# A change to a kernel

A Trainium2 kernel in raw Bass. Each change is traced through the code before it is run; then its result is given, and at the end why.

## The inputs

From the reference program:

~~~python
kernel_name = 'mk_flamingo_gated_d1_seqx_r8_66e871'
~~~

The reference program's inputs, by name, type and shape:

~~~text
x: float32 [8, 256, 128]
ctx_1024: float32 [8, 64, 128]
g_xattn: float32 [1]
g_ffn: float32 [1]
L0_xattn_Wq: float32 [128, 128]
L0_xattn_bq: float32 [128]
L0_xattn_Wk: float32 [128, 128]
L0_xattn_bk: float32 [128]
L0_xattn_Wv: float32 [128, 128]
L0_xattn_bv: float32 [128]
L0_xattn_Wo: float32 [128, 128]
L0_xattn_bo: float32 [128]
L0_ffn_w_router: float32 [128, 8]
L0_ffn_w1: float32 [8, 128, 512]
L0_ffn_b1: float32 [8, 512]
L0_ffn_w2: float32 [8, 512, 128]
L0_ffn_b2: float32 [8, 128]
~~~

## The kernel

This version passes the check below. Parts that the changes do not touch are left out, as marked.

~~~python
import concourse.bass as bass
import numpy as np
from concourse import mybir
from contextlib import ExitStack
F32 = mybir.dt.float32
BF16 = mybir.dt.bfloat16
I32 = mybir.dt.int32
U32 = mybir.dt.uint32
ALU = mybir.AluOpType
ACT = mybir.ActivationFunctionType
AX = mybir.AxisListType
P = 128
B, S, D = 8, 256, 128
N = 64
HEADS = 16
HD = D // HEADS
TOPK = 32
E_N = 8
F = 512
FC = F // P
TILES = B * S // P
PAIRS = HEADS // 2
# ... lines 23 to 26 left out
HN = N // 2
HALF = TOPK // 2
DROPPED = P * HEADS * (N - TOPK)
EPS = 1e-5
CHUNKS = 2
CT = TILES // CHUNKS
UNITS = CT + E_N - 1
RING = 4
WW = 2 * F + FC + D
C_ID, C_HM, C_IOTA = 0, 128, 144
C_EDGE = C_IOTA + E_N
C_UPTO = C_EDGE + CT
# ... lines 39 to 45 stand in the diff
    with ctx:
        def sb(name, shape, dt=F32):
            return ctx.enter_context(nc.sbuf_tensor(name, shape, dt))
        def ps(name, shape):
            return ctx.enter_context(nc.psum_tensor(name, shape, F32))
        def sem(name):
            return ctx.enter_context(nc.semaphore(name))
        x_all = sb("x_all", [P, TILES, D])
        const = sb("const", [P, C_W])
        ident = const[:, C_ID:C_ID + P]
        head_mask = const[:, C_HM:C_HM + HEADS]
        iota8 = const[:, C_IOTA:C_IOTA + E_N]
        edges = const[:, C_EDGE:C_EDGE + CT]
# ... lines 59 to 67 left out
        wr = sb("wr", [P, E_N])
        ctx_t = sb("ctx_t", [P, B, 2, N])
# ... lines 70 to 74 left out
        tg = sb("tg", [P, 2])
        k_t = sb("k_t", [P, B, N])
        kb = sb("kb", [P, B, HEADS, N])
        vb = sb("vb", [P, B, PAIRS, VW])
        stats = sb("stats", [P, 2, 6])
        mv = sb("mv", [P, 2, 2])
        rstd = sb("rstd", [P, 2, 3])
# ... lines 82 to 84 left out
        s_sb = sb("s_sb", [P, 2, HEADS, N])
        hi = sb("hi", [P, HEADS, HN])
        pairs = sb("pairs", [P, 2 * HEADS, HN])
        rest = sb("rest", [P, 2 * HEADS, HN])
        ranks = sb("ranks", [P, 2 * HEADS, HALF])
        cross = sb("cross", [P, HEADS, HALF])
        limit = sb("limit", [P, HEADS])
        row_max = sb("row_max", [P, 2, HEADS])
        z_sb = sb("z_sb", [P, 2, PAIRS, P])
        drop = sb("drop", [P, 2, HEADS, N], BF16)
        drop_copy = sb("drop_copy", [P, HEADS * N], BF16)
        count = sb("count", [P, 1])
        count_all = sb("count_all", [1, 1], I32)
        work = sb("work", [P, HEADS, N])
        work8 = sb("work8", [P, HEADS, 8])
        drop_id = sb("drop_id", [P, P], BF16)
        p_t = sb("p_t", [P, PAIRS, P])
        rden = sb("rden", [P, HEADS])
        cn = sb("cn", [P, D])
        c_t = sb("c_t", [P, P])
        x1_all = sb("x1_all", [P, TILES, D])
        stats2 = sb("stats2", [P, 6])
        mv2 = sb("mv2", [P, 2])
        rstd2 = sb("rstd2", [P, 3])
        xn2 = sb("xn2", [P, 2, D])
        xn2_all = sb("xn2_all", [P, TILES, D])
        xn2_t = sb("xn2_t", [P, P])
        top8 = sb("top8", [P, 8])
        idx8 = sb("idx8", [P, 8], U32)
        idxf = sb("idxf", [P, 1])
        dl = sb("dl", [P, 8])
        el = sb("el", [P, 8])
        esum = sb("esum", [P, 1])
        share = sb("share", [P, 1])
        share_all = sb("share_all", [P, TILES])
        chosen = sb("chosen", [P, TILES, E_N], BF16)
        before = sb("before", [P, P], BF16)
        ones_bf = sb("ones_bf", [P, P], BF16)
        full = sb("full", [P, E_N, CT])
# ... lines 124 to 127 left out
        place = sb("place", [P, CT, E_N])
        place_own = sb("place_own", [P, CT, E_N])
        slot_f = sb("slot_f", [P, CT])
        slot = sb("slot", [P, CHUNKS, CT], U32)
# ... lines 132 to 140 left out
        y_back = sb("y_back", [P, CHUNKS, CT, D])
        o_sb = sb("o_sb", [P, CHUNKS, CT, D])
        ps_s = ps("ps_s", [P, HEADS, N])
# ... lines 144 to 147 left out
        ps_rank = ps_y01[0][:, D:D + CT * E_N].rearrange("p (t e) -> p t e", e=E_N)
        ps_total = ps_y01[0][:, D + CT * E_N:D + (CT + 1) * E_N]
# ... lines 150 to 153 left out
        ps_c = ps_x2 = ps_att[:, 144:272]
        ps_o = ps_att[:, 272:400]
        ps_l = ps_att[:, 400:408]
# ... lines 157 to 162 left out
        st1_raw, st1, var1, rsq1, r1 = sem("st1_raw"), sem("st1"), sem("var1"), sem("rsq1"), sem("r1")
        xn_ready, xt_mm, xt_ready, q_mm, q_ready = sem("xn_ready"), sem("xt_mm"), sem("xt_ready"), sem("q_mm"), sem("q_ready")
        s_mm, s_ready = sem("s_mm"), sem("s_ready")
        paired, max_ready, negated = sem("paired"), sem("max_ready"), sem("negated")
        found, removed = sem("found"), sem("removed")
        crossed, limit_ready, drop_ready, z_ready = sem("crossed"), sem("limit_ready"), sem("drop_ready"), sem("z_ready")
        count_ready, count_mm, count_read, drop_ok = sem("count_ready"), sem("count_mm"), sem("count_read"), sem("drop_ok")
        drop_id_set, p_mm, pt_ready = sem("drop_id_set"), sem("p_mm"), sem("pt_ready")
        pv_mm, rden_ready, cn_ready, c_mm, ct_ready, o_mm = sem("pv_mm"), sem("rden_ready"), sem("cn_ready"), sem("c_mm"), sem("ct_ready"), sem("o_mm")
        x1_ready = sem("x1_ready")
        st2_raw, st2, var2, rsq2, r2 = sem("st2_raw"), sem("st2"), sem("var2"), sem("rsq2"), sem("r2")
        xn2_kept = sem("xn2_kept")
        xn2_ready, x2_mm, x2_ready, l_mm = sem("xn2_ready"), sem("x2_mm"), sem("x2_ready"), sem("l_mm")
        top_ready, dl_ready, el_ready, idx_ready = sem("top_ready"), sem("dl_ready"), sem("el_ready"), sem("idx_ready")
        share_a, idxf_ready, share_ready, chosen_ready = sem("share_a"), sem("idxf_ready"), sem("share_ready"), sem("chosen_ready")
# ... lines 178 to 191 left out
        def run(step_of, first, last):
            def go(eng):
                def peeled(k):
                    j = 2 * (k - FIRST_UNITS)
                    js = range(j, UNITS if k == TILES else j + 2) if FIRST_UNITS <= k <= TILES else ()
                    step_of(k, k % 2, k, k // 2, [Unit(0, j, j % RING, j // RING) for j in js])
                k = first
                for a, b in LOOPS:
                    for k in range(k, min(a, last)):
                        peeled(k)
                    with eng.Fori(a // 2, b // 2) as i:
                        for par in range(2):
                            slots = range(2 * par, 2 * par + 2) if a >= FIRST_UNITS else ()
                            step_of(i * 2 + par, par, None, i,
                                    [Unit(0, i * 4 - 2 * FIRST_UNITS + u, u, i - FIRST_UNITS // 2) for u in slots])
                    k = b
                for k in range(k, last):
                    peeled(k)
            return go
# ... lines 211 to 217 left out
        def has(k, lag):
            return k is None or 0 <= k - lag < TILES
        def later(k, lag, n):
            return k is None or k - lag >= n
        @block.sync
        def _(sp):
# ... lines 224 to 227 left out
            sp.dma_start(x_all[:, 2:TILES, :], t["x"][:, 2:TILES, :]).then_inc(x_rest, 16)
            sp.wait_ge(zeros_set, 1)
            for ch in range(CHUNKS):
                sp.dma_start(t["xs"][ch].rearrange("(j p) d -> p j d", p=P),
                             zeros[:].unsqueeze(1).to_broadcast([P, UNITS, D])).then_inc(cleared, 16)
            def load(u):
                e = sp.value_load(expert[0:1, u.chunk, bass.ds(u.j, 1)], min_val=0, max_val=E_N - 1)
                sp.dma_start(w_ring[:, u.slot, :], t["w"][bass.ds(e, 1), :, :].rearrange("a p n -> (a p) n")
                             ).then_inc(w_in[u.slot], 16)
                sp.dma_start(xs_ring[:, u.slot, :], t["xs"][u.chunk][bass.ds(u.j * P, P), :]).then_inc(xs_in[u.slot], 16)
            def store_then_load(u, more):
                sp.wait_ge(y_ready, u.n + 3)
                sp.dma_start(t["ys"][u.chunk][bass.ds(u.j * P, P), :],
                             y_all[:, bass.ds(u.j, 1), :].rearrange("p a d -> p (a d)")).then_inc(y_out, 16)
                if more:
                    load(Unit(u.chunk, u.j + RING, u.slot, 0))
            def first_loads(ch):
                sp.wait_ge(expert_ready, ch + 1)
                sp.wait_ge(scattered, 16 * CT * (ch + 1))
# ... lines 247 to 249 left out
            with sp.Fori(LOOPS[1][0] // 2, LOOPS[1][1] // 2) as i:
                for u in range(RING):
                    store_then_load(Unit(0, i * RING - 2 * FIRST_UNITS + u, u, 0), True)
            for j in range(2 * (LOOPS[1][1] - FIRST_UNITS), UNITS):
# ... lines 254 to 261 left out
            for ch in range(CHUNKS):
                for tt in range(CT):
                    sp.wait_ge(out_ready, ch * CT + tt + 1)
                    sp.dma_start(t["out"][:, ch * CT + tt, :], o_sb[:, ch, tt, :]).then_inc(stored, 16)
            sp.wait_ge(stored, 16 * TILES)
        @block.gpsimd
        def _(pool):
# ... lines 269 to 280 left out
            def rsqrt(st_sem, var_sem, rsq_sem, r_sem, mv_, r_, n):
                pool.wait_ge(st_sem, n + 1)
                pool.nop(nofuse=True)
                nc.gpsimd.tensor_scalar(r_[:, 2:3], mv_[:, 1:2], EPS, None, ALU.add).then_inc(var_sem, 1)
                pool.wait_ge(var_sem, n + 1)
                nc.gpsimd.tensor_tensor(r_[:, 0:1], r_[:, 2:3], half_neg[:], ALU.pow).then_inc(rsq_sem, 1)
                pool.wait_ge(rsq_sem, n + 1)
                pool.nop(nofuse=True)
                nc.gpsimd.tensor_scalar(r_[:, 1:2], mv_[:, 0:1], r_[:, 0:1], -1.0, ALU.mult, ALU.mult).then_inc(r_sem, 1)
            def spread_keys(b):
                nc.gpsimd.tensor_tensor(kb[:, b, :, :], k_t[:, b, :].unsqueeze(1).to_broadcast([P, HEADS, N]),
                                        head_mask.unsqueeze(2).to_broadcast([P, HEADS, N]),
                                        ALU.mult).then_inc(kb_ready, 1)
            def scatter(ch):
                pool.wait_ge(cleared, 16 * CHUNKS)
                pool.wait_ge(slot_ready, ch + 1)
                pool.wait_ge(xn2_kept, CT * (ch + 1))
                for tt in range(CT):
                    nc.gpsimd.indirect_dma_start(
                        t["xs"][ch], bass.IndirectOffsetOnAxis(slot[:, ch, tt:tt + 1], 0),
                        xn2_all[:, ch * CT + tt, :], None).then_inc(scattered, 16)
            def gather(ch):
                pool.wait_ge(y_out, 16 * UNITS * (ch + 1))
                for tt in range(CT):
                    nc.gpsimd.indirect_dma_start(
# ... lines 306 to 319 stand in the diff
                        pool.wait_ge(p_mm, k - 1)
# ... lines 321 to 332 stand in the diff
        @block.scalar
        def _(act):
            act.dma_start(wk[:], t["wk"]).then_inc(w_kv, 16)
            act.dma_start(ctx_t[:], t["ctx"]).then_inc(w_kv, 16)
            act.dma_start(bk[:], t["bk"]).then_inc(w_kv, 16)
            act.dma_start(wv[:], t["wv"]).then_inc(w_kv, 16)
            act.dma_start(bv_row[:], t["bv"]).then_inc(w_kv, 16)
            act.dma_start(gates[:], t["gates"]).then_inc(w_late, 16)
            act.dma_start(wo[:], t["wo"]).then_inc(w_late, 16)
            act.dma_start(bo_row[:], t["bo"]).then_inc(w_late, 16)
            act.dma_start(wr[:], t["wr"]).then_inc(w_late, 16)
            for free_two in (xs_ready, h_ready, y_ready):
                act.sem_inc(free_two, 2)
            def norm(xin, r_, out, r_sem, n, out_sem):
                act.wait_ge(r_sem, n + 1)
                nc.scalar.activation(out, xin, ACT.Identity, scale=r_[:, 0:1], bias=r_[:, 1:2]).then_inc(out_sem, 1)
            def unit_rows(u):
                act.wait_ge(xs_mm, u.n + 1)
                act.wait_ge(h_mm, u.n + 1)
                nc.scalar.activation(xs_t[:, u.slot % 2, :], ps_xs, ACT.Copy).then_inc(xs_ready, 1)
            def unit_hidden(u):
                act.wait_ge(h_mm, u.n + 3)
                act.wait_ge(y_mm, u.n + 1)
                for c in range(FC):
                    last = nc.scalar.activation(h_t[:, u.slot % 2, c, :], ps_h[u.slot % 2][:, c, :], ACT.Relu,
                                                bias=w_ring[:, u.slot, 2 * F + c:2 * F + c + 1])
                last.then_inc(h_ready, 1)
            def unit_out(u):
                act.wait_ge(y_mm, u.n + 3)
                nc.scalar.activation(y_all[:, bass.ds(u.j, 1), :].rearrange("p a d -> p (a d)"), ps_y[u.slot % 2], ACT.Copy
# ... lines 363 to 379 stand in the diff
                        act.wait_ge(pv_mm, k - 1)
                    nc.scalar.activation(p_t[:], ps_p, ACT.Exp, scale=SCALE).then_inc(pt_ready, 1)
                if u[1]:
                    unit_rows(u[1])
                if has(kk, -1):
                    act.wait_ge(s_mm, k + 2)
                    if later(kk, -1, 2):
# ... lines 387 to 399 stand in the diff
                    unit_rows(u[2])
                    unit_hidden(u[2])
                if u[1]:
# ... lines 403 to 416 stand in the diff
                    nc.scalar.activation(xn_t[:, par, :], ps_xt, ACT.Copy).then_inc(xt_ready, 1)
                    if kk == -2:
# ... lines 419 to 430 stand in the diff
                    for hh in range(2):
                        rows = slice(64 * hh, 64 * hh + 64)
                        src = ps_p[rows, :, :].rearrange("p b (j h d) -> p b j h d", h=2, d=HD)[:, :, :, hh, :]
                        nc.scalar.activation(vb[rows, :, :, hh * HD:hh * HD + HD], src, ACT.Copy).then_inc(v_ready, 1)
                    act.wait_ge(w_late, 64)
                    nc.scalar.activation(tg[:], gates[:], ACT.Tanh).then_inc(gate_ready, 1)
# ... lines 437 to 443 stand in the diff
                unit_hidden(u)
                unit_out(u)
            second_chunk(act, unit)
        @block.vector
        def _(dve):
            def find(k, r, side):
                src = rest if r else pairs
                for g in range(side * HEADS, side * HEADS + HEADS):
                    last = nc.vector.max(ranks[:, g, 8 * r:8 * r + 8], src[:, g, :])
                last.then_inc(found, 1)
            def remove(k, side):
                dve.wait_ge(found, 4 * k + 1 + side)
                dve.nop(nofuse=True)
                for g in range(side * HEADS, side * HEADS + HEADS):
                    last = nc.vector.match_replace(rest[:, g, :], ranks[:, g, 0:8], pairs[:, g, :], NEG)
                last.then_inc(removed, 1)
            def drop_exactly(par):
                dve.drain()
                nc.vector.tensor_copy(work[:], s_sb[:, par])
                with dve.Fori(0, TOPK // 8):
                    dve.drain()
                    for h in range(HEADS):
                        nc.vector.max(work8[:, h, :], work[:, h, :])
                    dve.drain()
                    for h in range(HEADS):
                        nc.vector.match_replace(work[:, h, :], work8[:, h, :], work[:, h, :], NEG)
                dve.drain()
                nc.vector.tensor_scalar(drop[:, par], work[:], NEG, None, ALU.is_gt)
                dve.drain()
            def check_ties(k, par, kk):
                if not has(kk, 1):
                    return
                nxt = (par + 1) % 2
                dve.wait_ge(count_mm, k)
                nc.vector.tensor_copy(count_all[:], ps_count).then_inc(count_read, 1)
                dve.wait_ge(count_read, k)
                dve.nop(nofuse=True)
                dve.reg_load(left_out, count_all[:])
                with dve.If_ne(left_out, DROPPED):
                    drop_exactly(nxt)
                dve.drain().then_inc(drop_ok, 1)
            def dispatch(ch):
                p0 = 10 * ch + 1
                dve.wait_ge(rank_mm, ch + 1)
                nc.vector.tensor_tensor(full[:], ps_total.unsqueeze(2).to_broadcast([P, E_N, CT]),
                                        edges.unsqueeze(1).to_broadcast([P, E_N, CT]), ALU.is_gt).then_inc(plan, 1)
                dve.wait_ge(plan, p0)
                nc.vector.tensor_reduce(n_units[:], full[:], AX.X, ALU.add).then_inc(plan, 1)
                dve.wait_ge(plan, p0 + 1)
                nc.vector.tensor_tensor(upto[:], n_units[:].unsqueeze(1).to_broadcast([P, E_N, E_N]),
                                        upto_mask.rearrange("p (a b) -> p a b", b=E_N), ALU.mult).then_inc(plan, 1)
                dve.wait_ge(plan, p0 + 2)
                nc.vector.tensor_reduce(last_unit[:], upto[:], AX.X, ALU.add).then_inc(plan, 1)
                dve.wait_ge(plan, p0 + 3)
                nc.vector.tensor_tensor(first_unit[:], last_unit[:], n_units[:], ALU.subtract).then_inc(plan, 1)
                dve.wait_ge(plan, p0 + 4)
                nc.vector.scalar_tensor_tensor(place[:], first_unit[:].unsqueeze(1).to_broadcast([P, CT, E_N]), float(P),
                                               ps_rank, ALU.mult, ALU.add).then_inc(plan, 1)
                dve.wait_ge(plan, p0 + 5)
                nc.vector.tensor_tensor(place_own[:], place[:], chosen[:, ch * CT:ch * CT + CT, :], ALU.mult).then_inc(plan, 1)
                dve.wait_ge(plan, p0 + 6)
                nc.vector.tensor_reduce(slot_f[:], place_own[:], AX.X, ALU.add).then_inc(plan, 1)
                nc.vector.tensor_tensor(past[:], last_unit[0:1, :].unsqueeze(1).to_broadcast([1, UNITS, E_N]),
                                        unit_no[0:1, :].unsqueeze(2).to_broadcast([1, UNITS, E_N]), ALU.is_le).then_inc(plan, 1)
                dve.wait_ge(plan, p0 + 7)
                nc.vector.tensor_copy(slot[:, ch, :], slot_f[:]).then_inc(slot_ready, 1)
                dve.wait_ge(plan, p0 + 8)
                nc.vector.tensor_reduce(expert_f[:], past[:], AX.X, ALU.add).then_inc(plan, 1)
                dve.wait_ge(plan, p0 + 9)
                nc.vector.tensor_scalar(expert[:, ch, :], expert_f[:], float(E_N - 1), None, ALU.min).then_inc(expert_ready, 1)
            def combine(ch):
                for tt in range(CT):
                    tile = ch * CT + tt
                    if tt == 0:
                        dve.wait_ge(y_in, 16 * CT * (ch + 1))
                    nc.vector.scalar_tensor_tensor(o_sb[:, ch, tt, :], y_back[:, ch, tt, :], share_all[:, tile:tile + 1],
# ... lines 520 to 541 stand in the diff
                    if kk == 0:
                        dve.wait_ge(x_rest, 16)
                    if later(kk, -2, 2):
                        dve.wait_ge(r1, k + 1)
                    nc.vector.bn_stats(stats[:, par, :], x_all[:, bass.ds(k + 2, 1), :].rearrange("p a d -> p (a d)")
                                       ).then_inc(st1_raw, 1)
                    dve.wait_ge(st1_raw, k + 3)
# ... lines 549 to 558 stand in the diff
                    nc.vector.reciprocal(rden[:].rearrange("p (j h) -> p j h", h=2), den).then_inc(rden_ready, 1)
                    dve.wait_ge(rden_ready, k)
                    nc.vector.tensor_tensor(cn[:].rearrange("p (j h d) -> p j h d", h=2, d=HD),
# ... lines 562 to 569 stand in the diff
                        dve.wait_ge(gate_ready, 1)
                    x1 = x1_all[:, bass.ds(k - 1, 1), :].rearrange("p a d -> p (a d)")
# ... lines 572 to 577 stand in the diff
                    dve.wait_ge(st2_raw, k)
                    if later(kk, 1, 1):
# ... lines 580 to 629 stand in the diff
            combine(0)
            combine(1)
        @block.tensor
        def _(pe):
            def unit_rows(u, fronts):
                pe.wait_ge(xs_in[u.slot], u.uses * 16)
                pe.wait_ge(xs_ready, u.n + 2)
                pe.wait_ge(q_ready, fronts)
                nc.tensor.transpose(ps_xs, xs_ring[:, u.slot, :], ident).then_inc(xs_mm, 1)
            def unit_hidden(u):
                pe.wait_ge(w_in[u.slot], u.uses * 16)
                pe.wait_ge(h_ready, u.n + 1)
                pe.wait_ge(xs_ready, u.n + 3)
                for c in range(FC):
                    last = nc.tensor.matmul(ps_h[u.slot % 2][:, c, :], w_ring[:, u.slot, c * P:c * P + P],
                                            xs_t[:, u.slot % 2, :], start=True, stop=True)
                last.then_inc(h_mm, 1)
            def unit_out(u):
                pe.wait_ge(y_ready, u.n + 1)
                pe.wait_ge(h_ready, u.n + 3)
                y = ps_y[u.slot % 2]
                for c in range(FC):
                    nc.tensor.matmul(y, h_t[:, u.slot % 2, c, :], w_ring[:, u.slot, F + c * D:F + c * D + D],
                                     start=(c == 0), stop=False)
                nc.tensor.matmul(y, ones_row[:], w_ring[0:1, u.slot, 2 * F + FC:WW], start=False, stop=True).then_inc(y_mm, 1)
            def rank(ch):
                pe.wait_ge(chosen_ready, CT * (ch + 1))
                pe.wait_ge(before_set, 1)
                own = chosen[:, ch * CT:ch * CT + CT, :]
                nc.tensor.matmul(ps_rank, before[:], own, start=True, stop=False)
                for tt in range(CT - 1):
                    left = CT - 1 - tt
                    nc.tensor.matmul(ps_rank[:, tt + 1:CT, :], ones_bf[:],
                                     own[:, tt:tt + 1, :].to_broadcast([P, left, E_N]), start=False, stop=(left == 1))
                for tt in range(CT):
                    last = nc.tensor.matmul(ps_total, ones_bf[:], own[:, tt, :], start=(tt == 0), stop=(tt == CT - 1))
                last.then_inc(rank_mm, 1)
            def step(k, par, kk, half, units):
                nxt = (par + 1) % 2
                att = has(kk, 1)
# ... lines 670 to 681 stand in the diff
                        pe.wait_ge(expert_ready, 1)
                    unit_rows(u[0], fronts)
                    unit_hidden(u[0])
                if att:
                    pe.wait_ge(drop_ok, k)
                    pe.wait_ge(z_ready, k)
                    if kk == 1:
                        pe.wait_ge(drop_id_set, 1)
                    pe.wait_ge(s_ready, (k + 1) if kk is None or kk < TILES else TILES)
                    for j in range(PAIRS):
                        nc.tensor.matmul(ps_p[:, j, :], z_sb[:, nxt, j, :], ident, start=True, stop=False, is_transpose=True)
                        last = nc.tensor.matmul(ps_p[:, j, :], drop[:, nxt, 2 * j:2 * j + 2, :].rearrange("p h n -> p (h n)"),
                                                drop_id[:], start=False, stop=True)
                    last.then_inc(p_mm, 1)
                if u[1]:
# ... lines 697 to 707 stand in the diff
                    if kk == -1:
                        pe.wait_ge(v_ready, 2)
                    if not att and later(kk, -1, 1):
                        pe.wait_ge(s_ready, k + 1)
                    for hh in range(2):
                        last = nc.tensor.matmul(ps_s[:, 8 * hh:8 * hh + 8, :], q_t[:, nxt, :],
# ... lines 714 to 723 stand in the diff
                    pe.wait_ge(ct_ready, k)
                    if kk == 1:
                        pe.wait_ge(w_late, 64)
# ... lines 727 to 743 stand in the diff
                        pe.wait_ge(q_ready, k + 2)
                    if units:
                        pe.wait_ge(xs_ready, units[-1].n + 3)
                    nc.tensor.transpose(ps_xt, xn[:, par, :], ident).then_inc(xt_mm, 1)
                    pe.wait_ge(xt_ready, k + 3)
                    if kk == -2:
                        pe.wait_ge(w_q, 32)
                    nc.tensor.matmul(ps_q, wq[:], xn_t[:, par, :], start=True, stop=True).then_inc(q_mm, 1)
            pe.sem_inc(h_mm, 2)
            pe.sem_inc(y_mm, 2)
            pe.wait_ge(w_kv, 80)
            nc.tensor.matmul(ps_s[:, 0:8, :], wk[:], ctx_t[:, :, 0, :], start=True, stop=True).then_inc(k_mm, 1)
            pe.wait_ge(consts_set, 4)
            pe.wait_ge(k_ready, 1)
            for b in range(B):
                nc.tensor.matmul(ps_p[:, b, :], ctx_t[:, b, :, :].rearrange("p a n -> p (a n)"), wv[:], start=True, stop=False)
# ... lines 760 to 766 stand in the diff
                unit_rows(u, TILES)
                unit_hidden(u)
                unit_out(u)
            second_chunk(pe, unit)
def kernel(**inputs):
    import concourse.bacc as bacc
    from concourse.bass_utils import run_bass_kernel_spmd
    a = {n: np.asarray(v) for n, v in inputs.items()}
    L = "L0_xattn_"
# ... lines 776 to 780 left out
    const[:, C_EDGE:C_EDGE + CT] = P * np.arange(CT)
# ... lines 782 to 785 left out
    arrays = {
        "x": a["x"].reshape(TILES, P, D).transpose(1, 0, 2),
# ... lines 788 to 793 left out
        "wr": a[M + "w_router"],
# ... lines 795 to 799 left out
        ], axis=2),
# ... lines 801 to 807 left out
    out = nc.dram_tensor("out", (TILES, P, D), F32, kind="ExternalOutput").ap()
# ... lines 809 to 813 left out
    return r.results[0]["out"].reshape(B, S, D)
~~~

## The check

Each version is built for the chip and then run in the instruction-level simulator with its race detector on. The run must end, and the outputs must be finite and agree with the reference within bounds. A version can fail by a data race, a semaphore race, a deadlock, NaN or inf, wrong values, a read of memory that it has not written, or a refusal by the build. The simulator fills memory that was never written with NaN and refuses most reads of bytes that still belong to an earlier tile. The race detector takes semaphore waits and drains, with what follows from them, as order. Queue order serves between TensorE's matmuls and transposes, except in the row-tile case below; on another engine it does not order a compute instruction's write after an earlier compute instruction's read, whatever the distance. It also counts as data races, when nothing orders them, two engines on one PSUM bank and 32-partition quadrant, reads included; two matmuls from different row tiles of one tiling mode into one bank and quadrant; and two Pool instructions in which different Q7 cores both read or both write the same 16 partitions, the cores being counted from each operand's start partition. A wait on an engine's compute instruction covers its earlier compute instructions. Most reads of SBUF or PSUM bytes last written under another tensor's name are refused, padding included.

## Change 1, to the kernel above

~~~diff
--- before.py
+++ after.py
@@ -39,7 +39,7 @@
 C_UNIT = C_UPTO + E_N * E_N
 C_BEFORE = C_UNIT + UNITS
 C_W = C_BEFORE + P
-LOOPS = ((2, 8), (10, 14))
+LOOPS = ((4, 8), (10, 14))
 FIRST_UNITS = 10
 def build(nc, t):
     ctx = ExitStack()
@@ -306,14 +306,9 @@
                         y_back[:, ch, tt, :], None, t["ys"][ch],
                         bass.IndirectOffsetOnAxis(slot[:, ch, tt:tt + 1], 0)).then_inc(y_in, 16)
             def step(k, par, kk, half, units):
-                if has(kk, -2):
-                    rsqrt(st1, var1, rsq1, r1, mv[:, par, :], rstd[:, par, :], k + 2)
                 if kk == -2:
                     pool.wait_ge(k_ready, 1)
-                    for b in range(B):
-                        spread_keys(b)
-                if kk == CT + 1:
-                    scatter(0)
+                    spread_keys(0)
                 if has(kk, 0):
                     pool.wait_ge(max_ready, k + 1)
                     if later(kk, 0, 2):
@@ -321,12 +316,20 @@
                     nc.gpsimd.tensor_tensor(z_sb[:, par].rearrange("p j (h n) -> p (j h) n", h=2), s_sb[:, par],
                                             row_max[:, par].unsqueeze(2).to_broadcast([P, HEADS, N]),
                                             ALU.subtract).then_inc(z_ready, 1)
+                if has(kk, 2):
+                    pool.wait_ge(xn2_ready, k - 1)
+                    nc.gpsimd.tensor_copy(xn2_all[:, bass.ds(k - 2, 1), :].rearrange("p a d -> p (a d)"), xn2[:, par, :]
+                                          ).then_inc(xn2_kept, 1)
+                if has(kk, -2):
+                    rsqrt(st1, var1, rsq1, r1, mv[:, par, :], rstd[:, par, :], k + 2)
+                if kk == -2:
+                    for b in range(1, B):
+                        spread_keys(b)
                 if has(kk, 1):
                     rsqrt(st2, var2, rsq2, r2, mv2[:], rstd2[:], k - 1)
-                    pool.wait_ge(xn2_ready, k)
-                    nc.gpsimd.tensor_copy(xn2_all[:, bass.ds(k - 1, 1), :].rearrange("p a d -> p (a d)"), xn2[:, (par + 1) % 2, :]
-                                          ).then_inc(xn2_kept, 1)
-            run(step, -2, TILES + 1)(pool)
+                if kk == CT + 1:
+                    scatter(0)
+            run(step, -2, TILES + 2)(pool)
             gather(0)
             scatter(1)
             gather(1)
@@ -363,17 +366,32 @@
                                      ).then_inc(y_ready, 1)
             def step(k, par, kk, half, units):
                 nxt = (par + 1) % 2
-                sel, att = has(kk, 0), has(kk, 1)
+                sel, att, rou = has(kk, 0), has(kk, 1), has(kk, 2)
                 u = units + [None] * (3 - len(units))
-                if u[0]:
-                    unit_rows(u[0])
+                if att:
+                    act.wait_ge(drop_ready, k)
+                    if later(kk, 1, 1):
+                        act.wait_ge(count_mm, k - 1)
+                    nc.scalar.activation(drop_copy[:], drop[:, nxt].rearrange("p h n -> p (h n)"), ACT.Copy,
+                                         accum_out=count[:]).then_inc(count_ready, 1)
+                if rou:
+                    if later(kk, 2, 1):
+                        act.wait_ge(xn2_kept, k - 2)
+                    norm(x1_all[:, bass.ds(k - 2, 1), :], rstd2, xn2[:, par, :], r2, k - 2, xn2_ready)
                 if sel:
                     act.wait_ge(paired, 2 * k + 2)
                     if later(kk, 0, 1):
                         act.wait_ge(found, 4 * k)
                     nc.scalar.activation(pairs[:, HEADS:2 * HEADS, :], hi[:], ACT.Copy, scale=-1.0).then_inc(negated, 1)
+                if rou:
+                    act.wait_ge(x2_mm, k - 1)
+                    nc.scalar.activation(xn2_t[:], ps_x2, ACT.Copy).then_inc(x2_ready, 1)
                 if u[0]:
+                    unit_rows(u[0])
                     unit_hidden(u[0])
+                if rou:
+                    act.wait_ge(dl_ready, k - 1)
+                    nc.scalar.activation(el[:], dl[:], ACT.Exp, accum_out=esum[:]).then_inc(el_ready, 1)
                 if att:
                     act.wait_ge(p_mm, k)
                     if later(kk, 1, 1):
@@ -387,13 +405,13 @@
                         act.wait_ge(z_ready, k)
                         act.wait_ge(drop_ok, k)
                     nc.scalar.activation(s_sb[:, nxt], ps_s[:], ACT.Copy).then_inc(s_ready, 1)
-                if u[1]:
-                    unit_hidden(u[1])
                 if att:
                     act.wait_ge(c_mm, k)
                     if later(kk, 1, 1):
                         act.wait_ge(o_mm, k - 1)
                     nc.scalar.activation(c_t[:], ps_c, ACT.Copy).then_inc(ct_ready, 1)
+                if u[1]:
+                    unit_hidden(u[1])
                 if u[0]:
                     unit_out(u[0])
                 if u[2]:
@@ -403,14 +421,6 @@
                     unit_out(u[1])
                 if u[2]:
                     unit_out(u[2])
-                if att:
-                    if later(kk, 1, 1):
-                        act.wait_ge(xn2_kept, k - 1)
-                    norm(x1_all[:, bass.ds(k - 1, 1), :], rstd2, xn2[:, nxt, :], r2, k - 1, xn2_ready)
-                    act.wait_ge(x2_mm, k)
-                    nc.scalar.activation(xn2_t[:], ps_x2, ACT.Copy).then_inc(x2_ready, 1)
-                    act.wait_ge(dl_ready, k)
-                    nc.scalar.activation(el[:], dl[:], ACT.Exp, accum_out=esum[:]).then_inc(el_ready, 1)
                 if has(kk, -2):
                     norm(x_all[:, bass.ds(k + 2, 1), :], rstd[:, par, :], xn[:, par, :], r1, k + 2, xn_ready)
                     act.wait_ge(xt_mm, k + 3)
@@ -419,12 +429,6 @@
                         act.wait_ge(w_q, 32)
                     act.wait_ge(q_mm, k + 3)
                     nc.scalar.activation(q_t[:, par, :], ps_q, ACT.Identity, bias=bq[:]).then_inc(q_ready, 1)
-                if sel:
-                    act.wait_ge(drop_ready, k + 1)
-                    if later(kk, 0, 1):
-                        act.wait_ge(count_mm, k)
-                    nc.scalar.activation(drop_copy[:], drop[:, par].rearrange("p h n -> p (h n)"), ACT.Copy,
-                                         accum_out=count[:]).then_inc(count_ready, 1)
                 if kk == -2:
                     act.wait_ge(v_mm, 1)
                     act.wait_ge(vb_zero, 3)
@@ -437,7 +441,7 @@
             act.wait_ge(w_kv, 80)
             act.wait_ge(k_mm, 1)
             nc.scalar.activation(k_t[:], ps_s[:, 0:8, :], ACT.Identity, bias=bk[:]).then_inc(k_ready, 1)
-            run(step, -2, TILES + 1)(act)
+            run(step, -2, TILES + 2)(act)
             act.wait_ge(y_out, 16 * UNITS)
             def unit(u):
                 unit_rows(u)
@@ -520,22 +524,46 @@
                                                    x1_all[:, tile, :], ALU.mult, ALU.add).then_inc(out_ready, 1)
             def step(k, par, kk, half, units):
                 nxt = (par + 1) % 2
-                sel, att, fr = has(kk, 0), has(kk, 1), has(kk, -2)
+                sel, att, rou, fr = has(kk, 0), has(kk, 1), has(kk, 2), has(kk, -2)
                 if sel:
                     dve.wait_ge(s_ready, k + 1)
-                    nc.vector.tensor_tensor(pairs[:, 0:HEADS, :], s_sb[:, par, :, 0:HN], s_sb[:, par, :, HN:N], ALU.min
-                                            ).then_inc(paired, 1)
                     if later(kk, 0, 1):
                         dve.wait_ge(negated, k)
                     nc.vector.tensor_tensor(hi[:], s_sb[:, par, :, 0:HN], s_sb[:, par, :, HN:N], ALU.max).then_inc(paired, 1)
-                    dve.wait_ge(paired, 2 * k + 2)
+                    nc.vector.tensor_tensor(pairs[:, 0:HEADS, :], s_sb[:, par, :, 0:HN], s_sb[:, par, :, HN:N], ALU.min
+                                            ).then_inc(paired, 1)
                     if later(kk, 0, 2):
                         dve.wait_ge(z_ready, k - 1)
                     nc.vector.tensor_reduce(row_max[:, par], hi[:], AX.X, ALU.max).then_inc(max_ready, 1)
+                    dve.wait_ge(paired, 2 * k + 2)
+                    dve.nop(nofuse=True)
                     find(k, 0, 0)
                 check_ties(k, par, kk)
-                if kk == CT + 1:
-                    dispatch(0)
+                if rou:
+                    dve.wait_ge(l_mm, k - 1)
+                    dve.nop(nofuse=True)
+                    nc.vector.max(top8[:], ps_l).then_inc(top_ready, 1)
+                    dve.wait_ge(top_ready, k - 1)
+                    nc.vector.tensor_scalar(dl[:], top8[:], top8[:, 0:1], None, ALU.subtract).then_inc(dl_ready, 1)
+                    nc.vector.max_index(idx8[:], top8[:], ps_l).then_inc(idx_ready, 1)
+                if sel:
+                    dve.wait_ge(negated, k + 1)
+                    dve.nop(nofuse=True)
+                    find(k, 0, 1)
+                if rou:
+                    dve.wait_ge(idx_ready, k - 1)
+                    nc.vector.tensor_copy(idxf[:], idx8[:, 0:1]).then_inc(idxf_ready, 1)
+                    dve.wait_ge(el_ready, k - 1)
+                    nc.vector.reciprocal(share[:], esum[:]).then_inc(share_a, 1)
+                    dve.wait_ge(idxf_ready, k - 1)
+                    nc.vector.tensor_scalar(chosen[:, bass.ds(k - 2, 1), :].rearrange("p a e -> p (a e)"), iota8, idxf[:],
+                                            None, ALU.is_equal).then_inc(chosen_ready, 1)
+                    dve.wait_ge(share_a, k - 1)
+                    nc.vector.tensor_scalar(share_all[:, bass.ds(k - 2, 1)], share[:], tg[:, 1:2], None, ALU.mult
+                                            ).then_inc(share_ready, 1)
+                if sel:
+                    remove(k, 0)
+                    remove(k, 1)
                 if fr:
                     if kk == -2:
                         dve.wait_ge(x_first, 16)
@@ -549,10 +577,9 @@
                     dve.nop(nofuse=True)
                     nc.vector.bn_aggr(mv[:, par, :], stats[:, par, :]).then_inc(st1, 1)
                 if sel:
-                    dve.wait_ge(negated, k + 1)
+                    dve.wait_ge(removed, 2 * k + 1)
                     dve.nop(nofuse=True)
-                    find(k, 0, 1)
-                    remove(k, 0)
+                    find(k, 1, 0)
                 if att:
                     dve.wait_ge(pv_mm, k)
                     den = ps_pv[:, :, 2 * HD:VW]
@@ -562,8 +589,17 @@
                                             ps_pv[:, :, 0:2 * HD].rearrange("p j (h d) -> p j h d", h=2),
                                             rden[:].rearrange("p (j h) -> p j h", h=2).unsqueeze(3).to_broadcast([P, PAIRS, 2, HD]),
                                             ALU.mult).then_inc(cn_ready, 1)
+                if kk == CT + 1:
+                    dispatch(0)
                 if sel:
-                    remove(k, 1)
+                    dve.wait_ge(removed, 2 * k + 2)
+                    dve.nop(nofuse=True)
+                    find(k, 1, 1)
+                    dve.wait_ge(found, 4 * k + 4)
+                    nc.vector.scalar_tensor_tensor(cross[:], ranks[:, HEADS:2 * HEADS, :], -1.0, ranks[:, 0:HEADS, :],
+                                                   ALU.mult, ALU.min).then_inc(crossed, 1)
+                    dve.wait_ge(crossed, k + 1)
+                    nc.vector.tensor_reduce(limit[:], cross[:], AX.X, ALU.max).then_inc(limit_ready, 1)
                 if att:
                     dve.wait_ge(o_mm, k)
                     if kk == 1:
@@ -572,6 +608,13 @@
                     nc.vector.scalar_tensor_tensor(x1, ps_o, tg[:, 0:1],
                                                    x_all[:, bass.ds(k - 1, 1), :].rearrange("p a d -> p (a d)"),
                                                    ALU.mult, ALU.add).then_inc(x1_ready, 1)
+                if sel:
+                    dve.wait_ge(limit_ready, k + 1)
+                    if later(kk, 0, 2):
+                        dve.wait_ge(p_mm, k - 1)
+                    nc.vector.tensor_tensor(drop[:, par], s_sb[:, par], limit[:].unsqueeze(2).to_broadcast([P, HEADS, N]),
+                                            ALU.is_le).then_inc(drop_ready, 1)
+                if att:
                     dve.wait_ge(x1_ready, k)
                     dve.nop(nofuse=True)
                     nc.vector.bn_stats(stats2[:], x1).then_inc(st2_raw, 1)
@@ -580,50 +623,11 @@
                         dve.wait_ge(r2, k - 1)
                     dve.nop(nofuse=True)
                     nc.vector.bn_aggr(mv2[:], stats2[:]).then_inc(st2, 1)
-                if sel:
-                    dve.wait_ge(removed, 2 * k + 1)
-                    dve.nop(nofuse=True)
-                    find(k, 1, 0)
-                if att:
-                    dve.wait_ge(l_mm, k)
-                    dve.nop(nofuse=True)
-                    nc.vector.max(top8[:], ps_l).then_inc(top_ready, 1)
-                    dve.wait_ge(top_ready, k)
-                    if later(kk, 1, 1):
-                        dve.wait_ge(el_ready, k - 1)
-                    nc.vector.tensor_scalar(dl[:], top8[:], top8[:, 0:1], None, ALU.subtract).then_inc(dl_ready, 1)
-                    nc.vector.max_index(idx8[:], top8[:], ps_l).then_inc(idx_ready, 1)
-                if sel:
-                    dve.wait_ge(removed, 2 * k + 2)
-                    dve.nop(nofuse=True)
-                    find(k, 1, 1)
-                if att:
-                    dve.wait_ge(idx_ready, k)
-                    nc.vector.tensor_copy(idxf[:], idx8[:, 0:1]).then_inc(idxf_ready, 1)
-                    dve.wait_ge(el_ready, k)
-                    nc.vector.reciprocal(share[:], esum[:]).then_inc(share_a, 1)
-                    dve.wait_ge(idxf_ready, k)
-                    nc.vector.tensor_scalar(chosen[:, bass.ds(k - 1, 1), :].rearrange("p a e -> p (a e)"), iota8, idxf[:],
-                                            None, ALU.is_equal).then_inc(chosen_ready, 1)
-                    dve.wait_ge(share_a, k)
-                    nc.vector.tensor_scalar(share_all[:, bass.ds(k - 1, 1)], share[:], tg[:, 1:2], None, ALU.mult
-                                            ).then_inc(share_ready, 1)
-                if sel:
-                    dve.wait_ge(found, 4 * k + 4)
-                    nc.vector.scalar_tensor_tensor(cross[:], ranks[:, HEADS:2 * HEADS, :], -1.0, ranks[:, 0:HEADS, :],
-                                                   ALU.mult, ALU.min).then_inc(crossed, 1)
-                    dve.wait_ge(crossed, k + 1)
-                    nc.vector.tensor_reduce(limit[:], cross[:], AX.X, ALU.max).then_inc(limit_ready, 1)
-                    dve.wait_ge(limit_ready, k + 1)
-                    if later(kk, 0, 2):
-                        dve.wait_ge(p_mm, k - 1)
-                    nc.vector.tensor_tensor(drop[:, par], s_sb[:, par], limit[:].unsqueeze(2).to_broadcast([P, HEADS, N]),
-                                            ALU.is_le).then_inc(drop_ready, 1)
             left_out = ctx.enter_context(dve.register("left_out"))
             dve.wait_ge(consts_in, 16)
             nc.vector.tensor_scalar(drop_id[:], ident, DROP, None, ALU.mult).then_inc(drop_id_set, 1)
             nc.vector.tensor_copy(before[:], const[:, C_BEFORE:C_BEFORE + P]).then_inc(before_set, 1)
-            run(step, -2, TILES + 1)(dve)
+            run(step, -2, TILES + 2)(dve)
             dve.wait_ge(chosen_ready, TILES)
             dispatch(1)
             dve.wait_ge(share_ready, TILES)
@@ -670,12 +674,13 @@
                 att_batch, next_batch = (half - 1 + par, half + par) if kk is None else ((kk - 1) // 2, (kk + 1) // 2)
                 fronts = k + 2 if kk is None else min(kk + 2, TILES)
                 u = units + [None] * (3 - len(units))
-                if kk == CT + 1:
-                    rank(0)
+                if has(kk, 2):
+                    pe.wait_ge(xn2_ready, k - 1)
+                    nc.tensor.transpose(ps_x2, xn2[:, par, :], ident).then_inc(x2_mm, 1)
+                    pe.wait_ge(x2_ready, k - 1)
+                    nc.tensor.matmul(ps_l, xn2_t[:], wr[:], start=True, stop=True).then_inc(l_mm, 1)
                 if att:
                     pe.wait_ge(count_ready, k)
-                    if later(kk, 1, 1):
-                        pe.wait_ge(idx_ready, k - 1)
                     nc.tensor.matmul(ps_count, count[:], ones_col[:], start=True, stop=True).then_inc(count_mm, 1)
                 if u[0]:
                     if kk == FIRST_UNITS:
@@ -697,11 +702,15 @@
                     unit_rows(u[1], fronts)
                 if att:
                     pe.wait_ge(pt_ready, k)
+                    if later(kk, 1, 1):
+                        pe.wait_ge(idx_ready, k - 1)
                     for j in range(PAIRS):
                         last = nc.tensor.matmul(ps_pv[:, j, :], p_t[:, j, :],
                                                 vb[:, bass.ds(att_batch, 1), j, :].rearrange("p a v -> p (a v)"),
                                                 start=True, stop=True)
                     last.then_inc(pv_mm, 1)
+                if kk == CT + 1:
+                    rank(0)
                 if has(kk, -1):
                     pe.wait_ge(q_ready, k + 2)
                     pe.wait_ge(kb_ready, B if kk is None or kk > 1 else next_batch + 1)
@@ -714,10 +723,6 @@
                                                 kb[:, bass.ds(next_batch, 1), 8 * hh:8 * hh + 8, :].rearrange("p a h n -> p (a h n)"),
                                                 start=True, stop=True)
                     last.then_inc(s_mm, 1)
-                if u[1]:
-                    unit_hidden(u[1])
-                if u[0]:
-                    unit_out(u[0])
                 if att:
                     pe.wait_ge(cn_ready, k)
                     nc.tensor.transpose(ps_c, cn[:], ident).then_inc(c_mm, 1)
@@ -727,17 +732,15 @@
                     nc.tensor.matmul(ps_o, c_t[:], wo[:], start=True, stop=False)
                     nc.tensor.matmul(ps_o, ones_row[:], bo_row[:], start=False, stop=True).then_inc(o_mm, 1)
                 if u[1]:
+                    unit_hidden(u[1])
+                if u[0]:
+                    unit_out(u[0])
+                if u[1]:
                     unit_out(u[1])
                 if u[2]:
                     unit_rows(u[2], fronts)
                     unit_hidden(u[2])
                     unit_out(u[2])
-                if att:
-                    pe.wait_ge(xn2_ready, k)
-                    nc.tensor.transpose(ps_x2, xn2[:, nxt, :], ident
-                                        ).then_inc(x2_mm, 1)
-                    pe.wait_ge(x2_ready, k)
-                    nc.tensor.matmul(ps_l, xn2_t[:], wr[:], start=True, stop=True).then_inc(l_mm, 1)
                 if has(kk, -2):
                     pe.wait_ge(xn_ready, k + 3)
                     if later(kk, -2, 1):
@@ -760,7 +763,7 @@
                 last = nc.tensor.matmul(ps_p[:, b, :], ones_row[:], bv_row[:], start=False, stop=True)
             last.then_inc(v_mm, 1)
             pe.wait_ge(consts_in, 16)
-            run(step, -2, TILES + 1)(pe)
+            run(step, -2, TILES + 2)(pe)
             rank(1)
             pe.wait_ge(expert_ready, 2)
             def unit(u):
~~~

### Trace

1. Hunks in order.
 - `LOOPS`: first hardware loop starts at 4, not 2.
 - Pool: z first, then the `xn2_all` copy (lag 2), then st1 `rsqrt`, `spread_keys(1..7)`, st2 `rsqrt`, and `scatter(0)`; last step is 17.
 - Act: the count Copy moves to step k for tile k-1; the xn2 norm, `xn2_t` and `el` move to lag 2; `c_t` comes before `unit_hidden(u[1])`.
 - DVE: `hi` before `pairs`, `row_max` before the `paired` wait; the router work moves to lag 2; `dispatch(0)` sits after `cn`; finds, removes and drop are interleaved differently.
 - PE: x2 and `ps_l` first; the `idx_ready` wait moves from count to pv; `rank(0)` after pv; units after o.

2. Loops and ends. k=-2..3 are peeled, 4..7 looped, 8..9 peeled, 10..13 looped, 14..17 peeled. Lag 2 inside the first loop names tiles 2..5, so no index is negative. At k=17 only `rou` holds (tile 15). `FIRST_UNITS <= k <= TILES` still gives units 0..7 in the loop, 8-9, 10-11, and 12-14 at k=16. The sync queue uses `LOOPS[1]`, unchanged. Counts end at 16 for `chosen_ready`, `xn2_kept` and `share_ready`.

3. Does a step deadlock? Take k=5.
 - Act counts after `drop_ready >= 5` (step 4), norms tile 3 after `r2 >= 4` (Pool step 4), then negates.
 - PE needs `xn2_ready >= 4`, `x2_ready >= 4`, `count_ready >= 5`.
 - DVE `check_ties` needs `count_mm >= 5`, then `l_mm >= 4`, and gives `dl_ready` 4, which Act's `el` needs before `p_t`.
 - PE's p needs `drop_ok >= 5`, already given. pv needs `pt_ready >= 5` and `idx_ready >= 4`, both reachable.
 - `o_mm` feeds x1 and st2, then Pool's rsqrt.

 No cycle appears. At k=10, PE does `unit_rows(u[0])` before p, and Act does rows and hidden before `el`, the same relative order.

4. k=9. PE's `rank(0)` needs `chosen_ready >= 8`; DVE gives tile 7 at step 9 before `cn`. `dispatch(0)` waits `rank_mm`, after pv. Pool's `scatter(0)` wants `xn2_kept >= 8`, met by tile 7 in that step, and `slot_ready` 1. DVE's later st2 does not wait for the scatter. It ends.

5. Does the count matmul collide with DVE reading `ps_l`, now that `idx_ready` no longer guards it? The printed slices place c, o and l in `ps_att`; the definition of `ps_count` is left out, so one bank is assumed. DVE's `nc.vector.max(top8[:], ps_l)` comes after `dve.wait_ge(count_mm, k)`, and pv waits `idx_ready >= k-1` before writing again. At k=17 there is no count. PE's x2 transpose at step k waits `xn2_ready`, which follows x1's read of `ps_o`. The bank stays ordered.

6. Does the later `dispatch(0)` read `ps_rank` while the front writes a neighbour? `ps_rank` is in `ps_y01[0]`; the lines that place `ps_xt`, `ps_q` and `ps_xs` are left out, so this is not decided. The old order put dispatch before `bn_stats`, the new one after, so an order has gone. The waits `q_ready, fronts` and `xs_ready` tie xt, q and xs together, but their bank is not printed.

7. Lag-2 buffers.
 - `xn2[:, par]`: overwriting waits `xn2_kept >= k-2`, and Act's earlier `x2_mm` wait covers PE.
 - `rstd2`: Pool rewrites it only after `pool.wait_ge(xn2_ready, k - 1)`, so tile k-2's norm has read it.
 - `mv2`: `dve.wait_ge(r2, k - 1)`.
 - `dl`: DVE waited for `el_ready` a step earlier.
 - `esum`: `dl_ready` of the next tile follows the reciprocal on DVE.
 - `idxf` at k=17 against chosen at k=16: `rden_ready >= 16` is a wait on a later DVE instruction and covers it.

8. Selection buffers. At step 5 `found` goes 21, 22 by the two first finds, 23, 24 by the second; `remove` waits 21 and 22, the finds wait `removed` 11 and 12. `drop[:, par]` is rewritten after `p_mm >= k-1`; PE waited `count_ready` before that p, so Act's read is done too. `s_sb[:, nxt]` waits `drop_ok`. These hold.

9. The `hi` hunk. Now DVE issues, at k=0:
 - `tensor_tensor(hi[:], ... ALU.max).then_inc(paired, 1)` makes `paired` 1;
 - `tensor_tensor(pairs[:, 0:HEADS, :], ... ALU.min)` makes it 2;
 - `tensor_reduce(row_max[:, par], hi[:], AX.X, ALU.max)` reads `hi`;
 - only then `dve.wait_ge(paired, 2 * k + 2)`.

 Does any wait lie between the write and read of `hi`? At k=0 none does. From k=2 there is `z_ready >= k-1`, which Pool gives for tile k-2, long before this `hi`. There is no drain. The removed order had `paired >= 2k+2` before the reduce. So a read after write on one non-TensorE engine rests on queue order with one instruction between.

10. What does that distance earn? The Trainium skill's VectorE page says a DVE read after write needs care despite the pipeline flush, and reports that one intervening DVE op removed the stale read. So values would likely be right on silicon. The check, however, takes waits and drains as order and grants queue order to TensorE. Its remark on distance names only a write after an earlier read. The kernel elsewhere waits even with an instruction between: `idxf`, then the reciprocal, then `wait_ge(idxf_ready)`. Read plainly, the `hi` pair is unordered, from the first tile.

11. Weighing. Waits, counts and lag-2 buffers close. The `ps_rank` bank question stays open, at k=9 only. The `hi` to `row_max` read is on every schedule from k=0 and comes first. The forecast is a data race on `hi`; the doubt is that the detector may accept a read behind a write with an instruction between, in which case the version would likely pass.

Verdict before the run: it fails with a data race (chance of passing: 45 in 100).

### Result

The version failed with a data race.

~~~text
RaceCondition: Single-core race (core 0)
READ(hi) without proper synchronization with prior op WRITE(hi) which is DVE instruction #7, but this READ is only synchronized with DVE instructions through #5.
Prior Instruction I-1914 : DVE TensorTensor wait:S[s_ready]>=1 out=[dt.float32@hi_set:[[512, 128], [1, 512]]] in=[dt.float32@s_sb_set:[[2048, 128], [64, 16], [1, 32]], dt.float32@s_sb_set+32:[[2048, 128], [64, 16], [1, 32]]] op=AluOpType.max  update:S[paired]++1
Current Instruction I-1916 : DVE TensorReduce out=[dt.float32@row_max_set:[[32, 128], [1, 16]]] in=[dt.float32@hi_set:[[512, 128], [32, 16], [1, 32]]] op=AluOpType.max axis=AxisListType.X  update:S[max_ready]++1
~~~

## Trying a fix

Steps 9 and 10 found this fault. DVE #7, I-1914, writes `hi` and raises `paired`; I-1916 reads it for `row_max`, synchronized only through #5. The reduce needs `paired` at 2k+1 first, which keeps the new `hi`-before-`pairs` order and the later 2k+2 wait before the find.

~~~diff
--- before.py
+++ after.py
@@ -535,4 +535,5 @@
                     if later(kk, 0, 2):
                         dve.wait_ge(z_ready, k - 1)
+                    dve.wait_ge(paired, 2 * k + 1)
                     nc.vector.tensor_reduce(row_max[:, par], hi[:], AX.X, ALU.max).then_inc(max_ready, 1)
                     dve.wait_ge(paired, 2 * k + 2)
~~~

Each tile raises `paired` twice, first by the `hi` write, so 2k+1 covers exactly that write. The `pairs` increment is uncounted but follows the counted one on DVE, as `past` follows `slot_f` in `dispatch`, so no semaphore race is expected. The wait needs only issued DVE work, so it adds no deadlock. The remaining doubt is the bank of `ps_rank` at step 9, which rests on left-out lines; the other reordered buffers close. Chance of passing: 83 in 100.

The patched version passed the check.

The run confirms that the added wait removes the race on `hi` and that no second fault shows in the simulator; the patched version was not run on a chip. The patch cures the fault: every other line of the change stays, and the `pairs` minimum may still be in flight when the reduce starts. The one order it adds is that of the `hi` write before the reduce. The forecast's doubt about the bank of `ps_rank` rests on left-out lines.

## Why change 1 failed

The check's own text decides the case: it takes waits and drains as order and grants queue order to TensorE, so a read after a write on DVE needs one of them, and one instruction between does not count. Before the change `hi` was written second, and `dve.wait_ge(paired, 2 * k + 2)` stood before the reduce.

For the chip, the Trainium skill's VectorE page reports that a semaphore or one intervening DVE op each removed the stale read. The `pairs` minimum is such an op, so likely only the checker objects; the page's measurements were of other instructions.

The trace in hindsight. The forecast was right. Step 9 decided it, by listing the three DVE instructions and finding no wait between the write and the read of `hi`; step 10 drew the right rule. Recounted: `paired` goes 1 then 2 at k=0, `found` 21 to 24 and `removed` 11, 12 at step 5, units 12-14 at k=16; all hold.

The result settles step 11's doubt: the detector does not accept a read behind a write with one instruction between. Step 5 assumed the bank of `ps_count`, whose line is left out, and step 6 left the `ps_rank` bank open for the same reason. The patched version keeps both orders and passes, so the simulator finds no race there and no second fault.

To carry over. When a change swaps two producers on an engine other than TensorE or moves a consumer above an existing wait, check that a wait that covers the write, or a drain, still lies between each write and its read; an unrelated instruction between them does not satisfy this check, even where the skill page saw it suffice on silicon.
